# A change to a kernel

A Trainium2 kernel in raw Bass for eight cores. Each change is traced through the code before it is run; then its result is given, and at the end why.

## The inputs

From the reference program:

~~~python
kernel_name = 'mk_seq_postln_d1_jaxref_1024_76fb9e'
def setup_inputs(seed: int = 0):
    np.random.seed(seed)
    _w = jnp.asarray
    def _L0_attn_setup():
        import jax, jax.numpy as jnp
        import numpy as np
        N_HEADS = 16
        ROPE_BASE = 10000.0
        def _rope_tables(seq_len, d_head, dtype):
            inv_freq = 1.0 / ROPE_BASE ** (jnp.arange(0, d_head, 2, dtype=jnp.float32) / d_head)
            t = jnp.arange(seq_len, dtype=jnp.float32)
            freqs = t[:, None] * inv_freq[None, :]
            return (jnp.cos(freqs).astype(dtype), jnp.sin(freqs).astype(dtype))
        def _apply_rope(x, cos, sin):
            half = x.shape[-1] // 2
            x1, x2 = (x[..., :half], x[..., half:])
            return jnp.concatenate([x1 * cos - x2 * sin, x2 * cos + x1 * sin], axis=-1)
        key = jax.random.key(seed)
        k1, k2, k3 = jax.random.split(key, 3)
        d_model = 1024
        x = jax.random.normal(k1, (2, 2048, d_model), dtype=jnp.float32)
        w_qkv = jax.random.normal(k2, (d_model, 3 * d_model), dtype=jnp.float32) * d_model ** (-0.5)
        w_out = jax.random.normal(k3, (d_model, d_model), dtype=jnp.float32) * d_model ** (-0.5)
        return {'x': x, 'w_qkv': w_qkv, 'w_out': w_out}
    _L0_attn_in = _L0_attn_setup()
    def _L0_ffn_setup():
        import jax, jax.numpy as jnp
        import numpy as np
        HIDDEN = 1024
        INNER = 4096
        def _weight_quant(w):
            scale = 1.0 / jnp.clip(jnp.mean(jnp.abs(w)), 1e-05)
            wq = jnp.clip(jnp.round(w * scale), -1.0, 1.0) / scale
            return w + jax.lax.stop_gradient(wq - w)
        def _act_quant(x):
            scale = 127.0 / jnp.clip(jnp.max(jnp.abs(x), axis=-1, keepdims=True), 1e-05)
            xq = jnp.clip(jnp.round(x * scale), -128.0, 127.0) / scale
            return x + jax.lax.stop_gradient(xq - x)
        def _bitlinear(x, w):
            return jnp.einsum('bsi,oi->bso', _act_quant(x), _weight_quant(w))
        key = jax.random.key(seed)
        k0, k1, k2, k3 = jax.random.split(key, 4)
        x = jax.random.normal(k0, (4, 2048, HIDDEN), dtype=jnp.float32)
        w_gate = jax.random.normal(k1, (INNER, HIDDEN), dtype=jnp.float32) / np.sqrt(HIDDEN)
        w_up = jax.random.normal(k2, (INNER, HIDDEN), dtype=jnp.float32) / np.sqrt(HIDDEN)
        w_down = jax.random.normal(k3, (HIDDEN, INNER), dtype=jnp.float32) / np.sqrt(INNER)
        return {'x': x, 'w_gate': w_gate, 'w_up': w_up, 'w_down': w_down}
    _L0_ffn_in = _L0_ffn_setup()
    _d = {
        "L0_attn_x": _L0_attn_in["x"],
        "L0_attn_w_qkv": _L0_attn_in["w_qkv"],
        "L0_attn_w_out": _L0_attn_in["w_out"],
        "L0_ffn_w_gate": _L0_ffn_in["w_gate"],
        "L0_ffn_w_up": _L0_ffn_in["w_up"],
        "L0_ffn_w_down": _L0_ffn_in["w_down"],
    }
    _x0 = _d["L0_attn_x"]
    _d["L0_attn_x"] = jax.random.normal(jax.random.fold_in(jax.random.key(seed), 1), (8, 2048, 1024), dtype=_x0.dtype)
    del _x0
    return _d
~~~

## The kernel

This version passes the check below. Parts that the changes do not touch are left out, as marked.

~~~python
import contextlib
import numpy as np
import ml_dtypes
import concourse.bass as bass
import concourse.mybir as mybir
from concourse.bass_utils import run_bass_kernel_spmd
F32 = mybir.dt.float32
F16 = mybir.dt.float16
BF16 = mybir.dt.bfloat16
FP8 = mybir.dt.float8e4
AF = mybir.ActivationFunctionType
ALU = mybir.AluOpType
# ... lines 13 to 19 left out
NT = 16
# ... lines 21 to 28 left out
RND16 = 1536.0
# ... lines 30 to 43 left out
    def wait_ge(self, s, v):
        if self.fresh(s, v):
            self.e.wait_ge(s, v)
    def on(self, ins, s, v):
        if self.fresh(s, v):
            ins.wait_op(s, v, "sem-ge")
        return ins
# ... lines 51 to 61 left out
        self.xconv = {}
# ... lines 63 to 72 left out
    def at(self, table, k):
        return table.get(k, ())
# ... lines 75 to 239 left out
    for it in range(NIT):
# ... lines 241 to 301 left out
def build_program():
# ... lines 303 to 305 left out
    d_wqk = nc.dram_tensor("wqk", [8, 128, UN], F32, kind="ExternalInput").ap()
    d_wv = nc.dram_tensor("wv", [4, 128, UN], F32, kind="ExternalInput").ap()
    d_wo = nc.dram_tensor("wo", [4, 128, UN], F32, kind="ExternalInput").ap()
    d_wg = nc.dram_tensor("wg", [16, 128, UN], F32, kind="ExternalInput").ap()
    d_wu = nc.dram_tensor("wu", [16, 128, UN], F32, kind="ExternalInput").ap()
    d_wd = nc.dram_tensor("wd", [16, 128, UN], F32, kind="ExternalInput").ap()
    d_cst = nc.dram_tensor("cst", [128, NCST], F32, kind="ExternalInput").ap()
    d_pos = nc.dram_tensor("pos", [128, 512], F32, kind="ExternalInput").ap()
    d_ones = nc.dram_tensor("ones", [128, 128], F32, kind="ExternalInput").ap()
    d_out = nc.dram_tensor("out", [S, D], F32, kind="ExternalOutput").ap()
    d_tern = [nc.dram_tensor(f"tern{m}", [128, 16 * UN], FP8, kind="Internal").ap()
# ... lines 317 to 322 stand in the diff
    es = contextlib.ExitStack()
    with es:
        def sem(name):
            return es.enter_context(nc.semaphore(name))
        def sems(name, n):
            return [sem(f"{name}{i}") for i in range(n)]
        place = {"n": 0}
        def at(name, off, shape, dt):
            place["n"] += 1
            size = int(np.prod(shape[1:])) * mybir.dt.size(dt)
            assert SB0 + off + size <= SBEND, (off, shape)
            t = nc.alloc_sbuf_tensor_at(f"{name}_{place['n']}", [shape[0], int(np.prod(shape[1:]))],
                                        dt, offset=SB0 + off)
            v = t[:]
            if len(shape) == 3:
                v = v.rearrange("p (a b) -> p a b", a=shape[1])
            if len(shape) == 4:
                v = v.rearrange("p (a b c) -> p a b c", a=shape[1], b=shape[2])
            return v
        K = 1024
        cst = at("cst", 0, [128, NCST], F32)
        ones = at("ones", 320, [128, 128], F32)
        part = at("part", 832, [128, 3, 16], F32)
# ... lines 346 to 352 stand in the diff
        o_xT = O
        o_V = o_xT + 32 * K
        o_QK = o_V + 32 * K
        o_cs = o_QK + 24 * K
        o_E = o_cs + 8 * K
        o_LR = o_E + 10 * K
        o_ao = o_LR + 8 * K
        o_wqk = o_ao + 2 * K
        o_swp = o_wqk + 8 * K
        o_pb = o_swp + 8 * K
        o_ring = o_pb + 16 * K
# ... lines 364 to 368 left out
        EZ = at("E", o_E, [128, 6, 1024], BF16)
        E = [EZ[:, i, :].rearrange("p (a b) -> p a b", a=2) for i in range(5)]
        Lb = [at("Lb", o_E + (12 + i) * K, [128, 256], F32) for i in range(2)]
        Rb = [at("Rb", o_E + (14 + i) * K, [128, 256], F32) for i in range(2)]
        ao = [at("ao", o_ao + i * K, [128, 512], BF16) for i in range(2)]
        wqk = [at("wqk", o_wqk + i * 4 * K, [128, 8, 256], BF16) for i in range(2)]
        swp = [at("swp", o_swp + i * 4 * K, [128, S], BF16) for i in range(2)]
        wv = at("wv", o_pb, [128, 8, 1024], BF16)
        cmp_ = [at("cmp", o_pb + i * 4 * K, [128, UN], FP8) for i in range(2)]
        f8o = [at("f8o", o_pb + 8 * K + i * 2 * K, [128, UN], FP8) for i in range(4)]
# ... lines 379 to 402 stand in the diff
            return es.enter_context(nc.psum_tensor(name, [128, n * 512], F32))[:]
        SCB = [banks(f"sc_{i}", 2) for i in range(2)]
        AV = [banks(f"av_{i}") for i in range(2)]
        SU = banks("su")
        PJ = banks("pj")
        SC = [b.rearrange("p (a b) -> p a b", a=2) for b in SCB]
        VB = [SCB[i // 2][:, (i % 2) * 512:(i % 2 + 1) * 512] for i in range(4)]
        G = [SCB[0][:, i * 512:(i + 1) * 512] for i in range(2)]
        U = [SCB[1][:, i * 512:(i + 1) * 512] for i in range(2)]
        OP = PJ
# ... lines 413 to 419 left out
        s_ring = sems("ring_in", NR)
        s_rfree = sems("ring_taken", NR)
# ... lines 422 to 431 left out
        s_sw = sems("swap_in", 2)
# ... lines 433 to 437 left out
        s_ln = sem("sums_read")
        s_rb = sem("inverse")
        s_ao = sem("ao_ready")
        s_aost = sems("ao_stored", 2)
        s_tern = sem("tern_unit")
        s_ts = sems("tern_stored", 4)
# ... lines 444 to 450 left out
        s_w = sems("w_in", 8)
        s_aoin = sems("aot_in", 2)
        s_xin = sems("xt_in", 2)
# ... lines 454 to 459 left out
        s_y1st = sems("y1_stored", 2)
# ... lines 461 to 463 left out
        s_g = sem("gate_chunk")
        s_sg = sem("silu_done")
        s_u = sem("up_chunk")
        s_h = sem("h_chunk")
        s_gs = sem("gscale_ready")
        s_hs = sem("hscale_ready")
# ... lines 470 to 487 stand in the diff
        def ring_full(L):
            return s_ring[P.slot[L]], 16 * (P.ord[L] + 1)
# ... lines 490 to 493 left out
        def parts_of(s):
            c, j, kc = STEPS[s]
# ... lines 496 to 513 left out
        def col(t, i):
            k = (t % 5) * 36 + i
            return st[:, k:k + 1]
        def cols(t, i, n):
# ... lines 518 to 528 stand in the diff
            sy = Waits(e)
            def proj_mm(c, w, nb, bank, kc, a, z):
                return e.matmul(bank[a:z, :], wqk[c % 2][:, kc, w * 128 + a:w * 128 + z],
                                xT[:, kc, nb * 512:(nb + 1) * 512], start=(kc == 0), stop=(kc == 7))
# ... lines 533 to 543 left out
            for g in range(NV):
                if g in (0, 8, 16):
                    for p in {0: (0, 1), 8: (2, 3), 16: (4, 5, 6, 7)}[g]:
                        c, w, nb, b = group_of(p)
                        proj_first(p)
                        for kc in range(8):
                            ins = proj_mm(c, w, nb, (PJ, SU)[b], kc, 0, 128)
                        ins.then_inc(s_pj, 1)
# ... lines 552 to 558 left out
                for kc in range(8):
                    ins = e.matmul(VB[g % 4], xT[:, kc, tq * 128:(tq + 1) * 128],
                                   wv[:, kc, hf * 512:(hf + 1) * 512], start=(kc == 0), stop=(kc == 7))
                ins.then_inc(s_v, 1)
            def scores(s):
                c, j, kc = STEPS[s]
# ... lines 565 to 570 left out
                for k, lo, a in parts_of(s):
                    for hh in range(2):
                        p0 = hh * 64
                        ins = e.matmul(SC[s % 2][:, hh, a:a + 512 - lo],
# ... lines 575 to 577 left out
            def attend(q, what):
                c, j, kc = STEPS[q]
# ... lines 580 to 595 left out
                for k, lo, at_ in parts_of(q):
                    for d in (range(2) if what == 0 else (0,)):
                        for par in range(2):
                            bs = [b for b in (par, par + 2) if b * 128 >= lo]
                            for hh in range(2 if bs else 0):
# ... lines 601 to 619 left out
                                ins = e.matmul(out, lhs, src, start=k == 0 and d == 0, stop=end)
                if what == 1:
                    ins.then_inc(s_at, 1)
            def fill(f):
                p, kc = 8 + f // 8, f % 8
# ... lines 625 to 629 left out
                ins = proj_mm(c, w, nb, PJ, kc, 64, 128)
                if kc == 7:
                    ins.then_inc(s_pj, 1)
            def outproj(t, hf, cs):
# ... lines 634 to 641 left out
                for c in cs:
                    ins = e.matmul(OP, aot[t % 2][:, c, :], wo[:, c, hf * 512:(hf + 1) * 512],
# ... lines 644 to 647 left out
            late = []
            for it in range(NIT):
# ... lines 650 to 661 left out
                late = [q for q in qs[-1:] if STEPS[q][2] == 0]
# ... lines 663 to 673 left out
            def gate_up(t, n):
                i = 8 * t + n
                for what in range(2):
# ... lines 677 to 681 left out
                    elif what == 0:
                        sy.wait_ge(s_sg, i - 1)
                    else:
                        sy.wait_ge(s_h, i - 1)
                    for kc in range(8):
# ... lines 687 to 729 stand in the diff
            on = sy.on
            step = [0]
# ... lines 732 to 734 left out
            def cast(dst, L):
                on(e.activation(dst, ring[P.slot[L]].rearrange("p (a b) -> p a b", a=dst.shape[1]), AF.Copy),
# ... lines 737 to 754 left out
            def rstd_early(t):
                step[0] += 1
                on(e.activation(col(t, 14), col(t, 13), AF.Ln, bias=c_(5)), s_st1, t + 1).then_inc(s_ach, 1)
                on(e.activation(col(t, 15), col(t, 14), AF.Exp, scale=-0.5), s_ach, step[0]).then_inc(s_rs1, 1)
            def xquant(t):
                if t == 0:
                    sy.wait_ge(s_wo, 4)
                else:
                    sy.wait_ge(s_xr, 16 * t)
                on(e.activation(xq, y1[t % 2], AF.Identity, bias=c_(6), scale=col(t, 18)),
                   s_x1, t + 1).then_inc(s_xq, 1)
            for it in range(NIT):
# ... lines 767 to 778 left out
                for q in (2 * it - 2, 2 * it - 1):
                    if 0 <= q < NSTEP and is_last(q):
                        n = block_of(q)
                        on(e.activation(Lb[n % 2], SU[:, 0:256], AF.Ln), s_at, q + 1).then_inc(s_ln, 1)
                        if n >= 2:
                            sy.wait_ge(s_ao, n - 1)
                        on(e.activation(Rb[n % 2], Lb[n % 2], AF.Exp, scale=-1.0), s_ln, n + 1).then_inc(s_rb, 1)
# ... lines 786 to 793 left out
            def silu(t, n):
                i = 8 * t + n
                sy.wait_ge(s_gs, t + 1)
                if i >= 2:
                    sy.wait_ge(s_h, i - 1)
                on(e.activation(sg[n % 2], G[n % 2], AF.Silu, scale=col(t, 19)), s_g, i + 1).then_inc(s_sg, 1)
            def hquant(t, gs):
                for g in gs:
                    for n in (2 * g, 2 * g + 1):
                        sy.wait_ge(s_hs, t + 1)
                        if t:
                            sy.wait_ge(s_hst[g], 16 * t)
                        e.activation(hq[:, n, :], h[:, n, :], AF.Identity, bias=c_(6),
                                     scale=col(t, 32)).then_inc(s_hq, 1)
            def root1(t):
                on(e.activation(col(t, 14), col(t, 13), AF.Sqrt, bias=c_(5)), s_st1, t + 1).then_inc(s_rs1, 1)
# ... lines 810 to 834 stand in the diff
            on = sy.on
            ch = [0]
            def link(ins):
                ch[0] += 1
                return ins.then_inc(s_dch, 1)
            def chained(ins):
                return on(ins, s_dch, ch[0])
# ... lines 842 to 849 left out
            chained(e.tensor_scalar(tb[7], tb[6], PI_CL, -PI_CL, ALU.min, ALU.max)).then_inc(s_arg, 1)
            link(on(e.tensor_tensor(tb[3], tb[1], tb[1], ALU.mult), s_sin, 3))
            chained(e.tensor_scalar(tbb[2], tb[3], -2.0, 1.0, ALU.mult, ALU.add)).then_inc(s_cos, 1)
# ... lines 853 to 864 left out
            def unit(u, L):
# ... lines 866 to 872 left out
                kind, m, n = u
                if kind == "A":
                    ins = on(e.tensor_reduce(part[:, m, n:n + 1], ring[i], AXX, ALU.add,
# ... lines 876 to 889 left out
                on(e.tensor_scalar(cmp_[x % 2], ring[i], wsc[:, m * 4:m * 4 + 1], F8_STEP, ALU.mult, ALU.min,
                                   saturate=False), *ring_full(L)).then_inc(s_rfree[i], 1)
                if x >= 4:
                    sy.wait_ge(s_ts[x % 4], 16 * (x // 4))
                on(e.tensor_scalar(f8o[x % 4], cmp_[x % 2], -F8_STEP, 1.0 / F8_STEP, ALU.max, ALU.mult,
                                   saturate=False), *ring_used(L)).then_inc(s_tern, 1)
# ... lines 896 to 924 left out
            def opadd(t, hf):
                y = half(y1[t % 2], hf)
                sy.wait_ge(s_xin[t % 2], 16 * (t // 2 + 1))
                if t < 2:
                    sy.wait_ge(s_tern, 32)
                else:
                    sy.wait_ge(s_y1st[t % 2], 16 * (t // 2))
                    sy.wait_ge(s_xq, t - 1)
                on(e.tensor_tensor(y, OP, half(xt[t % 2], hf), ALU.add), s_op, 2 * t + hf + 1).then_inc(s_opr, 1)
                link(on(e.bn_stats(cols(t, 6 * hf, 6), y), s_opr, 2 * t + hf + 1))
                if hf == 1:
                    chained(e.bn_aggr(cols(t, 12, 2), cols(t, 0, 12))).then_inc(s_st1, 1)
            def scale1(t):
                y = y1[t % 2]
                on(e.tensor_scalar(y, y, col(t, 12), col(t, 15), ALU.subtract, ALU.mult),
                   *((s_rs1, t + 1) if t < 2 else (s_dch, inverse_at[t]))).then_inc(s_y1, 1)
                link(on(e.tensor_reduce(col(t, 16), y, AXX, ALU.max, apply_absolute_value=True), s_y1, t + 1))
                link(chained(e.tensor_scalar(col(t, 17), col(t, 16), 1e-5, 1.0 / 127.0, ALU.max, ALU.mult)))
                chained(e.reciprocal(col(t, 18), col(t, 17))).then_inc(s_x1, 1)
                e.tensor_tensor(col(t, 19), col(t, 17), gmean, ALU.mult)
                e.tensor_tensor(col(t, 20), col(t, 17), umean, ALU.mult).then_inc(s_gs, 1)
            def rstd(t):
                link(on(e.reciprocal(col(t, 15), col(t, 14)), s_rs1, t + 1))
                inverse_at[t] = ch[0]
            def xconv(t):
                if t >= 2:
                    sy.wait_ge(s_u, 8 * (t - 1))
                on(e.tensor_scalar(xqT[t % 2].rearrange("p a b -> p (a b)"), xraw.rearrange("p a b -> p (a b)"),
                                   -RND16, None, ALU.add), s_xr, 16 * (t + 1)).then_inc(s_xT, 1)
# ... lines 954 to 971 left out
            for it in range(NIT):
                for m in P.thr[it]:
                    threshold(m)
                for k in P.slots[it]:
# ... lines 976 to 993 stand in the diff
                if t:
                    sy.wait_ge(s_hq, 8 * (t - 1) + n + 1)
                on(e.tensor_tensor(h[:, n, :], U[n % 2], sg[n % 2], ALU.mult), s_u, i + 1).then_inc(s_h, 1)
                link(on(e.tensor_reduce(col(t, 21 + n), h[:, n, :], AXX, ALU.max, apply_absolute_value=True),
                        s_h, i + 1))
            def hscale(t):
                link(chained(e.tensor_reduce(col(t, 29), cols(t, 21, 8), AXX, ALU.max)))
                sy.wait_ge(s_gs, t + 1)
                link(chained(e.tensor_scalar(col(t, 30), col(t, 29), col(t, 20), 1e-5, ALU.mult, ALU.max)))
                link(chained(e.reciprocal(col(t, 31), col(t, 30))))
# ... lines 1004 to 1063 stand in the diff
            on = sy.on
            for k, s, v in ((1, s_sin, 2), (0, s_sin, 2), (2, s_cos, 1)):
                sy.wait_ge(s, v)
# ... lines 1067 to 1087 left out
            for it in range(NIT):
# ... lines 1089 to 1098 left out
                    on(e.affine_select(tri, tri, pat, ALU.is_ge, 0.0, base=0, channel_multiplier=-1),
                       s_exp, s + 1).then_inc(s_mask, 1)
# ... lines 1101 to 1106 stand in the diff
            e.dma_start(out=cst, in_=d_cst).then_inc(s_cst, 16)
            e.dma_start(out=tb[0], in_=d_pos).then_inc(s_pos, 16)
            e.dma_start(out=ones, in_=d_ones).then_inc(s_one, 16)
            def load(L):
                i = P.slot[L]
                u = P.loads[L]
                src = {"qk": d_wqk, "x": d_xu, "v": d_wv, "wo": d_wo}.get(u[0])
                src = src[u[1]] if u[0] != "A" and u[0] != "B" else (d_wg, d_wu, d_wd)[u[1]][u[2]]
                if P.ord[L]:
                    sy.wait_ge(s_rfree[i], P.ord[L])
                e.dma_start(out=ring[i], in_=src).then_inc(s_ring[i], 16)
# ... lines 1118 to 1121 left out
            def store_ao(n):
                c, j = n // 4, n % 4
                sy.wait_ge(s_ao, n + 1)
# ... lines 1125 to 1139 left out
            def load_tile(t):
# ... lines 1141 to 1151 left out
                last = 28 + t // 4
# ... lines 1153 to 1159 left out
            def store_y1(t):
                sy.wait_ge(s_y1, t + 1)
                e.dma_start(out=d_y1[t], in_=y1[t % 2]).then_inc(s_y1st[t % 2], 16)
            def turn_x(t):
                sy.wait_ge(s_xq, t + 1)
                if t:
                    sy.wait_ge(s_xT, t)
                e.dma_start_transpose(out=xraw, in_=xq).then_inc(s_xr, 16)
# ... lines 1168 to 1192 left out
            for it in range(NIT):
                for k in P.slots[it]:
# ... lines 1195 to 1268 stand in the diff
    per = UN // cols
    a = w.reshape(kk // 128 // per, per, 128, nn // cols, cols)
# ... lines 1271 to 1310 left out
~~~

## The check

Each version is built for the chip and then run in the instruction-level simulator with its race detector on. The run must end, and the outputs must be finite and agree with the reference within bounds. A version can fail by a data race, a semaphore race, a deadlock, NaN or inf, wrong values, a read of memory that it has not written, or a refusal by the build. The simulator fills memory that was never written with NaN and refuses most reads of bytes that still belong to an earlier tile. The race detector takes semaphore waits and drains, with what follows from them, as order. Queue order serves between TensorE's matmuls and transposes, except in the row-tile case below; on another engine it does not order a compute instruction's write after an earlier compute instruction's read, whatever the distance. It also counts as data races, when nothing orders them, two engines on one PSUM bank and 32-partition quadrant, reads included; two matmuls from different row tiles of one tiling mode into one bank and quadrant; and two Pool instructions in which different Q7 cores both read or both write the same 16 partitions, the cores being counted from each operand's start partition. A wait on an engine's compute instruction covers its earlier compute instructions. Most reads of SBUF or PSUM bytes last written under another tensor's name are refused, padding included.

## Change 1, to the kernel above

~~~diff
--- before.py
+++ after.py
@@ -317,6 +317,7 @@
               for m in range(2)]
     d_aor = nc.dram_tensor("aor", [NP, 128, S], BF16, kind="Internal").ap()
     d_hq = nc.dram_tensor("hqs", [NT, 128, INNER], F16, kind="Internal").ap()
+    d_td = nc.dram_tensor("tds", [8, 128, 7 * 1024], FP8, kind="Internal").ap()
     d_y1 = nc.dram_tensor("y1s", [NT, 128, D], F32, kind="Internal").ap()
     d_tab = nc.dram_tensor("tab", [3, 32, S], BF16, kind="Internal").ap()
     P = plan_phase1()
@@ -346,7 +347,8 @@
         wsc = at("wsc", 1024, [128, 16], F32)
         tiny = at("tiny", 1088, [128, 64], F32)
         dsc = at("dsc", 64, [128, NT], F32)
-        st2 = at("st2", 128, [128, 40], F32)
+        st2 = at("st2", 2208 + 204 * 1024, [128, 80], F32)
+        ndsc = at("ndsc", 2208 + 204 * 1024 + 320, [128, NT], F32)
         st = at("st", 1344, [128, 180], F32)
         onesb = at("onesb", 2080, [128, 32], BF16)
         O = 2208
@@ -379,24 +381,24 @@
         ring = [at("ring", o_ring + i * 8 * K, [128, UN], F32) for i in range(NR)]
         tb = [at("tb", o_E + i * 2 * K, [128, 512], F32) for i in range(8)]
         tbb = [at("tbb", o_E + (16 + i) * K, [128, 512], BF16) for i in range(3)]
+        o_tail = o_ring + 32 * K
         TG = at("TG", o_xT, [128, 8, 4096], FP8)
-        TD = at("TD", o_V, [128, 32, 1024], FP8)
         TU = at("TU", o_ring, [128, 8, 4096], FP8)
         wo = at("wo", o_wqk, [128, 8, 1024], BF16)
+        TS = [at("TS", o_V + i * 8 * K, [128, 16, 512], FP8) for i in range(3)]
+        tdst = [at("tdst", o_V + i * 9 * K, [128, 9 * 1024], FP8) for i in range(2)]
+        hq = at("hq", o_V + 24 * K, [128, 8, 512], F16)
         h = at("h", o_QK, [128, 8, 512], F32)
-        y2 = at("y2", o_QK + 16 * K, [128, 1024], F32)
         xqT = [at("xqT", o_cs + i * 2 * K, [128, 8, 128], BF16) for i in range(2)]
         sg = [at("sg", o_cs + 4 * K + i * K, [128, 512], BF16) for i in range(2)]
-        hq = at("hq", o_E, [128, 8, 512], F16)
-        hqT = at("hqT", o_LR, [128, 32, 128], BF16)
+        AQ = [[at("AQ", o + i * 4 * K, [128, 16, 128], F16) for i in range(n)] for o, n in ((o_E, 5), (o_xT, 7))]
+        AQ[0] += [at("AQ", o_tail + (16 + 4 * i) * K, [128, 16, 128], F16) for i in range(2)]
         y1 = [at("y1", o_pb + i * 4 * K, [128, 1024], F32) for i in range(2)]
-        yr = [at("yr", o_pb + (2 + i) * 4 * K, [128, 1024], F32) for i in range(2)]
-        o_tail = o_ring + 32 * K
+        yr = [[at("yr", o + i * 4 * K, [128, 1024], F32) for i in range(2)] for o in (o_QK + 16 * K, o_pb + 8 * K)]
         xt = [at("xt", o_tail + i * 8 * K, [128, 1024], F32) for i in range(2)]
         aot = [at("aot", o_tail + 4 * K + i * 8 * K, [128, 8, 128], BF16) for i in range(2)]
         xq = at("xq", o_tail + 6 * K, [128, 1024], F16)
         xraw = at("xraw", o_tail + 14 * K, [128, 8, 128], F16)
-        hraw = at("hraw", o_tail + 16 * K, [128, 32, 128], F16)
         dstg = [at("dstg", o_tail + 16 * K, [128, UN], F32), at("dstg", o_LR, [128, UN], F32)]
         dcmp = [at("dcmp", o_QK + 16 * K + i * 2 * K, [128, UN], FP8) for i in range(2)]
         def banks(name, n=1):
@@ -470,18 +472,20 @@
         s_hq = sem("hq_chunk")
         s_hst = sems("hq_stored", 4)
         s_hr = sems("h_turned", 4)
-        s_hT = sem("hqT_quarter")
-        s_dn = sem("down_quarter")
-        s_dh = sem("down_half")
-        s_ev = sem("down_read")
-        s_yr = sems("yr_in", 2)
+        s_A = sem("a_operand")
+        s_prod = sem("product")
+        s_ts_in = sems("t_in", 3)
+        s_wa = sem("product_read")
+        s_yr = sems("yr_in", 4)
         s_st2 = sem("stats2")
         s_rt2 = sem("root2")
         s_o = sem("out_ready")
-        s_ot = sem("out_stored")
+        s_ot = sems("out_stored", 2)
         s_ds = sems("dstg_in", 2)
         s_dc = sem("dcmp_done")
         s_td = sem("td_unit")
+        s_comb = sem("td_combined")
+        s_tdst = sems("td_stored", 2)
         NV = 32
         LASTAT = NSTEP
         gmean, umean, dmean = wsc[:, 2:3], wsc[:, 6:7], wsc[:, 10:11]
@@ -518,11 +522,35 @@
             k = (t % 5) * 36 + i
             return st[:, k:k + n]
         def cols2(t, i, n):
-            k = (t % 2) * 20 + i
+            k = (t % 4) * 20 + i
             return st2[:, k:k + n]
         def half(ap, hf):
             return ap[:, hf * 512:(hf + 1) * 512]
         LAGD = 4
+        NPAIR = NT // 2
+        SLOT_OF = (2, 3, 1, 0, 5, 6, 4)
+        A_OF = (0, 3, 4, 5, 1, 2, 6)
+        A_NEED = (1, 2, 5, 6, 7, 9, 8)
+        GOES = (((0, 1, 1), (1, 1, 1)), ((0, 0, 1), (1, 0, 1)), ((0, 0, 1), (1, 1, 1)), ((0, 0, -1), (0, 1, 1)),
+                ((0, 0, 1),), ((1, 0, 1), (1, 1, -1)), ((1, 1, 1),))
+        READS = [sum(len(g) for g in GOES[:k]) for k in range(8)]
+        S_BANKS = (AV[0], AV[1], SU)
+        def before_read(k, y):
+            n = 0
+            for i in range(k):
+                for j, g in enumerate(GOES[i]):
+                    if g[:2] == y:
+                        n = READS[i] + j + 1
+            return n
+        def prods_after(t, n):
+            p = (t - LAGD) // 2
+            if t < LAGD or n % 2 == 0:
+                return []
+            if t == LAGD:
+                return {3: [(0, 0)], 5: [(0, 1)], 7: [(0, 2), (0, 3)]}.get(n, [])
+            if t % 2 == 0:
+                return [(p, n // 2)]
+            return [(p, 4 + n // 2)] if n < 7 else []
         block = es.enter_context(nc.Block())
         @block.tensor
         def _(e):
@@ -687,43 +715,32 @@
                         ins = e.matmul(bank[n % 2], xqT[t % 2][:, kc, :], W[:, n, kc * 512:(kc + 1) * 512],
                                        start=(kc == 0), stop=(kc == 7))
                     ins.then_inc((s_g, s_u)[what], 1)
-            def down(t, dst, last):
-                order = [(kc, hf) for kc in range(32) for hf in range(2)]
-                if last:
-                    order = [(kc, hf) for hf in range(2) for kc in range(32)]
-                for kc, hf in order:
-                    if kc == 0:
-                        if t == 0:
-                            sy.wait_ge(s_ao, 32)
-                        elif t < NT - LAGD:
-                            sy.wait_ge(s_ev, 2 * (t - 1) + hf + 1)
-                        elif t == NT - LAGD:
-                            sy.wait_ge(s_sg, 8 * NT)
-                        else:
-                            sy.wait_ge(s_ev, 2 * (t - 2) + hf + 1)
-                    if kc % 8 == 0:
-                        sy.wait_ge(s_hT, 4 * t + kc // 8 + 1)
-                    if kc % 2 == 0:
-                        sy.wait_ge(s_td, kc // 2 + 1)
-                    ins = e.matmul(dst[hf], hqT[:, kc, :], TD[:, kc, hf * 512:(hf + 1) * 512],
-                                   start=(kc == 0), stop=(kc == 31))
-                    if kc % 8 == 7 and hf == 1:
-                        ins.then_inc(s_dn, 1)
-                    elif kc == 31:
-                        ins.then_inc(s_dh, 1)
-            for t in range(NT + LAGD):
-                td = t - LAGD
-                if t < NT:
-                    if t + 2 < NT:
-                        outproj(t + 2, 0, range(8))
-                    for n in range(8):
-                        gate_up(t, n)
-                        if n == 1 and t + 2 < NT:
-                            outproj(t + 2, 1, range(8))
-                    if td >= 0:
-                        down(td, AV, False)
+            def product(p, k):
+                y = 7 * p + k
+                sy.wait_ge(s_A, 9 * p + A_NEED[k])
+                sy.wait_ge(s_ts_in[y % 3], 16 * (y // 3 + 1))
+                if y < 2:
+                    sy.wait_ge(s_ao, 32)
+                elif y == 2:
+                    sy.wait_ge(s_ln, 32)
                 else:
-                    down(td, AV if (t - NT) % 2 else G, td == NT - 1)
+                    sy.wait_ge(s_wa, READS[7] * ((y - 3) // 7) + READS[(y - 3) % 7 + 1])
+                for kc in range(16):
+                    ins = e.matmul(S_BANKS[y % 3], AQ[p // 7][A_OF[k]][:, kc, :], TS[y % 3][:, kc, :],
+                                   start=(kc == 0), stop=(kc == 15))
+                ins.then_inc(s_prod, 1)
+            for t in range(NT):
+                if t + 2 < NT:
+                    outproj(t + 2, 0, range(8))
+                for n in range(8):
+                    gate_up(t, n)
+                    if n == 1 and t + 2 < NT:
+                        outproj(t + 2, 1, range(8))
+                    for p, k in prods_after(t, n):
+                        product(p, k)
+            for p in (NPAIR - 2, NPAIR - 1):
+                for k in range(7):
+                    product(p, k)
         @block.scalar
         def _(e):
             sy = Waits(e)
@@ -810,25 +827,21 @@
             def root2(t):
                 on(e.activation(cols2(t, 14, 1), cols2(t, 13, 1), AF.Sqrt, bias=c_(5)),
                    s_st2, t + 1).then_inc(s_rt2, 1)
-            for t in range(NT + LAGD):
-                td = t - LAGD
-                if t < NT:
-                    for n in range(8):
-                        if 0 < t <= LAGD and n in (1, 2, 3):
-                            hquant(t - 1, [n])
-                        silu(t, n)
-                        if n == 1 and 1 <= t <= LAGD and t + 1 < NT:
-                            xquant(t + 1)
-                        if n == 3 and td >= 1:
-                            root2(td - 1)
-                        if n == 7 and t + 2 < NT:
-                            root1(t + 2)
-                            if t >= LAGD:
-                                xquant(t + 2)
-                    hquant(t, [0] if t < LAGD else range(4))
-                else:
-                    root2(td - 1)
-            root2(NT - 1)
+            for t in range(NT):
+                for n in range(8):
+                    if t > 0 and t != LAGD and n in (1, 2, 3):
+                        hquant(t - 1, [n])
+                    silu(t, n)
+                    if n == 1 and 1 <= t and t + 1 < NT:
+                        xquant(t + 1)
+                    if t > LAGD and t % 2 and n in (3, 7):
+                        root2(t - LAGD - 1 + n // 7)
+                    if n == 7 and t + 2 < NT:
+                        root1(t + 2)
+                hquant(t, range(4) if t == LAGD - 1 else [0])
+            hquant(NT - 1, [1, 2, 3])
+            for t in range(NT - LAGD, NT):
+                root2(t)
         @block.vector
         def _(e):
             sy = Waits(e)
@@ -976,18 +989,23 @@
                     run_slot(k)
             for k in P.tail:
                 run_slot(k)
-            def dunit(i, first):
-                k = i % 2
+            def dunit(x, first):
+                k, i, late = x % 2, x // 2, x % 2
                 if first:
-                    if i >= 2:
-                        sy.wait_ge(s_td, i - 1)
+                    if x >= 2:
+                        sy.wait_ge(s_td, x - 1)
                     on(e.tensor_scalar(dcmp[k], dstg[k], wsc[:, 8:9], F8_STEP, ALU.mult, ALU.min, saturate=False),
-                       s_ds[k], 16 * (i // 2 + 1)).then_inc(s_dc, 1)
+                       s_ds[k], 16 * (x // 2 + 1)).then_inc(s_dc, 1)
                 else:
                     sy.wait_ge(s_at, NSTEP)
-                    on(e.tensor_scalar(TD[:, 2 * i:2 * i + 2, :].rearrange("p a b -> p (a b)"), dcmp[k],
+                    if i >= 2:
+                        sy.wait_ge(s_tdst[i % 2], 16 * (i // 2))
+                        sy.wait_ge(s_comb, 5 * (i - 1))
+                    out = tdst[i % 2].rearrange("p (s k c) -> p k s c", s=9, k=2)
+                    out = out[:, :, 0:2, :] if late else out[:, :, 7:9, :]
+                    on(e.tensor_scalar(out, dcmp[k].rearrange("p (k s c) -> p k s c", k=2, s=2),
                                        -F8_STEP, 1.0 / F8_STEP, ALU.max, ALU.mult, saturate=False),
-                       s_dc, i + 1).then_inc(s_td, 1)
+                       s_dc, x + 1).then_inc(s_td, 1)
             def hchunk(t, n):
                 i = 8 * t + n
                 sy.wait_ge(s_sg, i + 1)
@@ -1004,60 +1022,147 @@
                 chained(e.tensor_scalar(col(t, 32), col(t, 31), col(t, 20), 127.0, ALU.mult,
                                         ALU.mult)).then_inc(s_hs, 1)
                 link(e.tensor_scalar(dsc[:, t:t + 1], col(t, 30), dmean, 1.0 / 127.0, ALU.mult, ALU.mult))
-            def hconv(t, g):
-                if t:
-                    sy.wait_ge(s_dn, 4 * (t - 1) + g + 1)
-                on(e.tensor_scalar(hqT[:, g * 8:(g + 1) * 8, :].rearrange("p a b -> p (a b)"),
-                                   hraw[:, g * 8:(g + 1) * 8, :].rearrange("p a b -> p (a b)"), -RND16, None,
-                                   ALU.add), s_hr[g], 16 * (t + 1)).then_inc(s_hT, 1)
-            def evac(t, src):
-                sy.wait_ge(s_yr[t % 2], 16 * (t // 2 + 1))
-                if t:
-                    sy.wait_ge(s_ot, 32 * t)
-                for hf in range(2):
-                    on(e.scalar_tensor_tensor(half(y2, hf), src[hf], dsc[:, t:t + 1], half(yr[t % 2], hf),
-                                              ALU.mult, ALU.add),
-                       *((s_dh, t + 1) if hf == 0 else (s_dn, 4 * t + 4))).then_inc(s_ev, 1)
-                    link(on(e.bn_stats(cols2(t, 6 * hf, 6), half(y2, hf)), s_ev, 2 * t + hf + 1))
+                link(e.tensor_scalar(ndsc[:, t:t + 1], col(t, 30), dmean, -1.0 / 127.0, ALU.mult, ALU.mult))
+            def flat(ap):
+                return ap.rearrange("p a b -> p (a b)")
+            def to_int(p, i):
+                A = flat(AQ[p // 7][i])
+                on(e.tensor_scalar(A, A, -RND16, None, ALU.add), s_hr[i], 32 * (p + 1)).then_inc(s_A, 1)
+            def mix(p, k):
+                a, b, c, d, x5, x6, x7 = [flat(A) for A in AQ[p // 7]]
+                if k in (2, 3, 6) and p in range(1, 7):
+                    sy.wait_ge(s_prod, 7 * (p - 1) + k + 1)
+                if k == 2:
+                    ins = on(e.tensor_tensor(x5, a, d, ALU.add), s_A, 9 * p + 2)
+                elif k == 3:
+                    ins = on(e.tensor_tensor(x6, a, b, ALU.add), s_A, 9 * p + 3)
+                elif k == 4:
+                    ins = on(e.tensor_tensor(b, b, d, ALU.subtract), s_A, 9 * p + 6)
+                elif k == 6:
+                    ins = on(e.tensor_tensor(x7, c, a, ALU.subtract), s_A, 9 * p + 4)
+                else:
+                    ins = on(e.tensor_tensor(c, c, d, ALU.add), s_A, 9 * p + 8)
+                ins.then_inc(s_A, 1)
+            def read(p, k):
+                for i, (tok, hf, sign) in enumerate(GOES[k]):
+                    t = 2 * p + tok
+                    y = half(yr[p % 2][tok], hf)
+                    sy.wait_ge(s_yr[2 * (p % 2) + tok], 16 * (p // 2 + 1))
+                    b = before_read(k, (tok, hf))
+                    if b:
+                        sy.wait_ge(s_wa, READS[7] * p + b)
+                    on(e.scalar_tensor_tensor(y, S_BANKS[(7 * p + k) % 3], (dsc if sign > 0 else ndsc)[:, t:t + 1], y,
+                                              ALU.mult, ALU.add), s_prod, 7 * p + k + 1).then_inc(s_wa, 1)
+                for i, (tok, hf, sign) in enumerate(GOES[k]):
+                    if not any((tok, hf) == g[:2] for m in range(k + 1, 7) for g in GOES[m]):
+                        t = 2 * p + tok
+                        link(on(e.bn_stats(cols2(t, 6 * hf, 6), half(yr[p % 2][tok], hf)),
+                                s_wa, READS[7] * p + READS[k] + i + 1))
+            def stats2(t):
                 chained(e.bn_aggr(cols2(t, 12, 2), cols2(t, 0, 12))).then_inc(s_st2, 1)
             def norm2(t):
+                y = yr[t // 2 % 2][t % 2]
                 link(on(e.reciprocal(cols2(t, 15, 1), cols2(t, 14, 1)), s_rt2, t + 1))
                 for hf in range(2):
-                    chained(e.tensor_scalar(half(y2, hf), half(y2, hf), cols2(t, 12, 1), cols2(t, 15, 1),
+                    chained(e.tensor_scalar(half(y, hf), half(y, hf), cols2(t, 12, 1), cols2(t, 15, 1),
                                             ALU.subtract, ALU.mult)).then_inc(s_o, 1)
-            for t in range(NT + LAGD):
-                td = t - LAGD
-                if t < NT:
-                    if t + 2 < NT:
+            for t in range(NT):
+                p = (t - LAGD) // 2
+                for n in range(8):
+                    if n == 0 and t + 2 < NT:
                         opadd(t + 2, 0)
-                    for n in range(8):
-                        hchunk(t, n)
-                        if n == 0 and 1 <= t <= LAGD and t + 1 < NT:
-                            scale1(t + 1)
-                        if t < LAGD:
-                            dunit(4 * t + n // 2, n % 2 == 0)
-                        if n == 1 and t + 2 < NT:
-                            opadd(t + 2, 1)
-                        if td >= 0 and n % 2 == 0:
-                            hconv(td, n // 2)
-                        if n == 3 and td >= 1:
-                            norm2(td - 1)
-                        if n == 5 and t + 1 < NT:
-                            xconv(t + 1)
-                        if n == 7 and t + 2 < NT:
-                            rstd(t + 2)
-                            if t >= LAGD:
-                                scale1(t + 2)
-                    hscale(t)
-                    if td >= 0 and t + 1 < NT:
-                        evac(td, AV)
-                else:
-                    for g in range(4):
-                        hconv(td, g)
-                    evac(td - 1, G if td - 1 in (NT - LAGD, NT - LAGD + 2) else AV)
-                    norm2(td - 1)
-            evac(NT - 1, AV)
-            norm2(NT - 1)
+                    hchunk(t, n)
+                    if n == 0 and 1 <= t and t + 1 < NT:
+                        scale1(t + 1)
+                    if t < LAGD:
+                        dunit(4 * t + n // 2, n % 2 == 0)
+                    if n == 1 and t + 2 < NT:
+                        opadd(t + 2, 1)
+                    if t >= LAGD and t % 2 == 0:
+                        m = n - 2 if t == LAGD else n
+                        if m == 0:
+                            to_int(p, 0)
+                            to_int(p, 3)
+                        elif m == 1:
+                            to_int(p, 1)
+                            to_int(p, 2)
+                        elif m == 2:
+                            read(p, 0)
+                            mix(p, 2)
+                        elif m == 3:
+                            mix(p, 3)
+                        elif m == 4:
+                            read(p, 1)
+                            mix(p, 4)
+                        elif m == 5:
+                            mix(p, 6)
+                        elif m == 6:
+                            read(p, 2)
+                        elif m == 7:
+                            mix(p, 5)
+                        if t > LAGD and n == 0:
+                            norm2(t - LAGD - 1)
+                    elif t >= LAGD:
+                        if n == 0:
+                            if p == 0:
+                                read(p, 2)
+                                mix(p, 5)
+                            read(p, 3)
+                        elif n == 2:
+                            read(p, 4)
+                            stats2(2 * p)
+                        elif n == 4:
+                            read(p, 5)
+                            norm2(2 * p)
+                        elif n == 6:
+                            read(p, 6)
+                            stats2(2 * p + 1)
+                        elif n == 7 and t == NT - 1:
+                            to_int(p + 1, 0)
+                            to_int(p + 1, 3)
+                    if n == 5 and t + 1 < NT:
+                        xconv(t + 1)
+                    if n == 7 and t + 2 < NT:
+                        rstd(t + 2)
+                hscale(t)
+            a, z = NPAIR - 2, NPAIR - 1
+            to_int(a, 1)
+            to_int(a, 2)
+            mix(a, 2)
+            mix(a, 3)
+            norm2(2 * a - 1)
+            read(a, 0)
+            mix(a, 4)
+            mix(a, 6)
+            read(a, 1)
+            mix(a, 5)
+            read(a, 2)
+            to_int(z, 0)
+            read(a, 3)
+            read(a, 4)
+            stats2(2 * a)
+            to_int(z, 3)
+            to_int(z, 1)
+            to_int(z, 2)
+            mix(z, 2)
+            read(a, 5)
+            norm2(2 * a)
+            mix(z, 3)
+            read(a, 6)
+            stats2(2 * a + 1)
+            mix(z, 4)
+            mix(z, 6)
+            read(z, 0)
+            mix(z, 5)
+            norm2(2 * a + 1)
+            for k in range(1, 5):
+                read(z, k)
+            stats2(2 * z)
+            norm2(2 * z)
+            read(z, 5)
+            read(z, 6)
+            stats2(2 * z + 1)
+            norm2(2 * z + 1)
         @block.gpsimd
         def _(e):
             sy = Waits(e)
@@ -1101,6 +1206,14 @@
                 for k in P.slots[it]:
                     for c, w, hh in P.at(P.swap, k):
                         swap(c, w, hh)
+            for i in range(8):
+                B21, B22, X1, X3, X4, X6, X7, B11, B12 = [tdst[i % 2][:, s * 1024:(s + 1) * 1024] for s in range(9)]
+                sy.wait_ge(s_td, 2 * i + 2)
+                e.tensor_tensor(X1, B11, B22, ALU.add, saturate=False).then_inc(s_comb, 1)
+                e.tensor_tensor(X3, B12, B22, ALU.subtract, saturate=False).then_inc(s_comb, 1)
+                e.tensor_tensor(X4, B21, B11, ALU.subtract, saturate=False).then_inc(s_comb, 1)
+                e.tensor_tensor(X6, B11, B12, ALU.add, saturate=False).then_inc(s_comb, 1)
+                e.tensor_tensor(X7, B21, B22, ALU.add, saturate=False).then_inc(s_comb, 1)
         @block.sync
         def _(e):
             sy = Waits(e)
@@ -1195,74 +1308,122 @@
                     run_slot(k)
             for k in P.tail:
                 run_slot(k)
-            def dload(i):
-                if i >= 2:
-                    sy.wait_ge(s_dc, i - 1)
-                elif i == 1:
+            def dload(x):
+                if x >= 2:
+                    sy.wait_ge(s_dc, x - 1)
+                elif x == 1:
                     sy.wait_ge(s_ao, 32)
                 else:
                     sy.wait_ge(s_wo, 4)
-                e.dma_start(out=dstg[i % 2], in_=d_wd[i]).then_inc(s_ds[i % 2], 16)
+                e.dma_start(out=dstg[x % 2], in_=d_wd[x // 2 + 8 * (x % 2)]).then_inc(s_ds[x % 2], 16)
+            def store_td(i):
+                sy.wait_ge(s_comb, 5 * i + 5)
+                e.dma_start(out=d_td[i], in_=tdst[i % 2][:, 1024:8 * 1024]).then_inc(s_tdst[i % 2], 16)
+            def load_ts(y):
+                for i in range(2):
+                    sy.wait_ge(s_tdst[i], 64)
+                if y >= 3:
+                    sy.wait_ge(s_prod, y - 2)
+                e.dma_start(out=TS[y % 3].rearrange("p (i b) c -> p i (b c)", i=8),
+                            in_=d_td.rearrange("i p (s c) -> p s i c", s=7)[:, SLOT_OF[y % 7]]
+                            ).then_inc(s_ts_in[y % 3], 16)
             def store_hq(t, g):
                 sy.wait_ge(s_hq, 8 * t + 2 * g + 2)
                 e.dma_start(out=d_hq[t][:, g * 1024:(g + 1) * 1024],
                             in_=hq[:, 2 * g:2 * g + 2, :].rearrange("p a b -> p (a b)")).then_inc(s_hst[g], 16)
-            def turn_h(t, g):
-                sy.wait_ge(s_hst[g], 16 * (t + 1))
-                if t:
-                    sy.wait_ge(s_hT, 4 * (t - 1) + g + 1)
-                else:
-                    sy.wait_ge(s_dc, 15)
-                e.dma_start_transpose(out=hraw[:, g * 8:(g + 1) * 8, :],
-                                      in_=d_hq[t][:, g * 1024:(g + 1) * 1024]).then_inc(s_hr[g], 16)
-            def load_yr(t):
-                sy.wait_ge(s_y1st[t % 2], 16 * (t // 2 + 1))
-                if t >= 2:
-                    sy.wait_ge(s_ev, 2 * (t - 2) + 2)
-                e.dma_start(out=yr[t % 2], in_=d_y1[t]).then_inc(s_yr[t % 2], 16)
+            def turn_h(p, i):
+                t = 2 * p + i // 2
+                for g in (2 * (i % 2), 2 * (i % 2) + 1):
+                    sy.wait_ge(s_hst[g], 16 * (t + 1))
+                    if p == 0:
+                        sy.wait_ge(s_dc, 16)
+                    elif p < 7:
+                        sy.wait_ge(s_prod, 7 * (p - 1) + A_OF.index(i) + 1)
+                        sy.wait_ge(s_A, 9 * p)
+                    else:
+                        sy.wait_ge(s_g, 8 * NT)
+                    e.dma_start_transpose(out=AQ[p // 7][i][:, 8 * (g % 2):8 * (g % 2) + 8, :],
+                                          in_=d_hq[t][:, g * 1024:(g + 1) * 1024]).then_inc(s_hr[i], 16)
+            def load_yr(p):
+                for tok in range(2):
+                    t = 2 * p + tok
+                    sy.wait_ge(s_y1st[t % 2], 16 * (t // 2 + 1))
+                    if p >= 2:
+                        sy.wait_ge(s_ot[p % 2], 64 * (p // 2))
+                    else:
+                        sy.wait_ge(s_td, 16)
+                    e.dma_start(out=yr[p % 2][tok], in_=d_y1[t]).then_inc(s_yr[2 * (p % 2) + tok], 16)
             def store_out(t):
                 for hf in range(2):
                     sy.wait_ge(s_o, 2 * t + hf + 1)
                     e.dma_start(out=d_out[t * 128:(t + 1) * 128, hf * 512:(hf + 1) * 512],
-                                in_=half(y2, hf)).then_inc(s_ot, 16)
+                                in_=half(yr[t // 2 % 2][t % 2], hf)).then_inc(s_ot[t // 2 % 2], 16)
             dload(0)
             dload(1)
-            for t in range(NT + LAGD):
-                td = t - LAGD
-                if t < NT:
-                    if td >= 0:
-                        load_yr(td)
-                    for n in range(8):
-                        if 0 < t <= LAGD and n in (1, 2, 3):
-                            store_hq(t - 1, n)
-                        if n == 0 and 1 <= t <= LAGD and t + 1 < NT:
-                            store_y1(t + 1)
-                        if n == 1 and 1 <= t <= LAGD and t + 1 < NT:
-                            turn_x(t + 1)
-                        if t < LAGD and n % 2 == 0 and 4 * t + n // 2 + 2 < 16:
-                            dload(4 * t + n // 2 + 2)
-                        if n == 1 and t + 4 < NT:
-                            load_tile(t + 4)
-                        if td >= 0 and n % 2 == 0 and td + 1 < NT:
-                            turn_h(td + 1, n // 2)
-                        if n == 3 and td >= 1:
-                            store_out(td - 1)
-                        if n == 7 and t >= LAGD and t + 2 < NT:
-                            store_y1(t + 2)
-                            turn_x(t + 2)
-                    if t == LAGD - 1:
-                        for g in range(4):
-                            turn_h(0, g)
-                    for g in ([0] if t < LAGD else range(4)):
+            for t in range(NT):
+                p = (t - LAGD) // 2
+                for n in range(8):
+                    if t > 0 and t != LAGD and n in (1, 2, 3):
+                        store_hq(t - 1, n)
+                    if n == 0 and 1 <= t and t + 1 < NT:
+                        store_y1(t + 1)
+                    if n == 1 and 1 <= t and t + 1 < NT:
+                        turn_x(t + 1)
+                    if t < LAGD and n % 2 == 0 and 4 * t + n // 2 + 2 < 16:
+                        dload(4 * t + n // 2 + 2)
+                    if n == 1 and t + 4 < NT:
+                        load_tile(t + 4)
+                    if t < LAGD and n in (2, 6) and 2 * t + n // 4 >= 1:
+                        store_td(2 * t + n // 4 - 1)
+                    if t == LAGD and n == 0:
+                        load_yr(0)
+                        store_td(7)
+                        for y in range(3):
+                            load_ts(y)
+                    for q, k in prods_after(t, n - 1) if n else prods_after(t - 1, 7):
+                        load_ts(7 * q + k + 3)
+                    if t > LAGD and t % 2:
+                        if n == 0:
+                            turn_h(p + 1, 0)
+                            turn_h(p + 1, 3)
+                        elif n == 3:
+                            load_yr(p + 1)
+                            turn_h(p + 1, 1)
+                        elif n == 5:
+                            turn_h(p + 1, 2)
+                        elif n == 6:
+                            store_out(2 * p)
+                    elif t > LAGD and n == 1:
+                        store_out(2 * p - 1)
+                if t == LAGD - 1:
+                    for g in range(4):
                         store_hq(t, g)
-                else:
-                    load_yr(td)
-                    for g in range(4):
-                        if td + 1 < NT:
-                            turn_h(td + 1, g)
-                    store_out(td - 1)
-            store_out(NT - 1)
-            e.wait_ge(s_ot, 32 * NT)
+                    for i in (0, 3, 1, 2):
+                        turn_h(0, i)
+                elif t < NT - 1:
+                    store_hq(t, 0)
+            a, z = NPAIR - 2, NPAIR - 1
+            store_hq(NT - 1, 0)
+            turn_h(z, 0)
+            turn_h(z, 1)
+            for n in range(1, 4):
+                store_hq(NT - 1, n)
+            turn_h(z, 3)
+            turn_h(z, 2)
+            load_ts(7 * a + 3)
+            load_ts(7 * a + 4)
+            store_out(2 * a - 1)
+            load_yr(z)
+            for y in range(7 * a + 5, 7 * NPAIR):
+                load_ts(y)
+                if y == 7 * z:
+                    store_out(2 * a)
+                elif y == 7 * z + 4:
+                    store_out(2 * a + 1)
+            store_out(2 * z)
+            store_out(2 * z + 1)
+            for i in range(2):
+                e.wait_ge(s_ot[i], 32 * NPAIR)
     return nc
 def _units(w, cols):
     kk, nn = w.shape
~~~

### Trace

1. Hunks in order.
- DRAM `d_td` [8,128,7168] FP8 is added.
- `st2` grows to 80 columns and moves to 2208+204K; `ndsc` is new.
- `TD`, `hqT`, `hraw` and `y2` go. `TS`×3, `tdst`×2 and `hq` sit at o_V, `AQ[0]` at o_E and o_tail+16K, `AQ[1]` at o_xT, and `yr` at o_QK+16K and o_pb+8K.
- Semaphores `s_A`, `s_prod`, `s_ts_in`, `s_wa`, `s_comb`, `s_tdst` are new; `s_yr` becomes four and `s_ot` two.
- Tables: seven products per tile pair.
- PE `down` becomes `product`, on AV[0], AV[1], SU.
- ScalarE: `hquant`, `xquant`, `root2` move.
- VectorE: `dunit`, `to_int`, `mix`, `read`, new tail.
- Pool: five FP8 sums per unit.
- Sync: `store_td`, `load_ts`, `turn_h`, `load_yr`, `store_out`, new tail.

2. Is the algebra right? With a,b,c,d = A11,A12,A21,A22, `A_OF = (0,3,4,5,1,2,6)` gives a, d, a+d, a+b, b−d, c+d, c−a. The stored slots are B22,X1,X3,X4,X6,X7,B11, and `SLOT_OF` picks B12−B22, B21−B11, B11+B22, B22, B21+B22, B11, B11+B12. `GOES` yields C12=M3+M5, C21=M4+M2, C11=M4+M1−M5+M7 and C22=M3+M1−M2+M6. That is Strassen. Scales apply per output token in `read`, so mixing tokens in A is linear. Integers up to ±254 are exact in F16, and ±2 in FP8.

3. Layout. `dload(x)` fetches `d_wd[x // 2 + 8 * (x % 2)]`, so odd x is the second half of K; `late` goes to slots 0:2 (B21,B22), else 7:9. `TS` kc = 2i+k matches AQ's 16 blocks. Shapes [128,8,1024] agree on both sides of `load_ts`.

4. Space. The blocks up to o_ring total 148K, the ring part 32K, the tail 24K: 204K after O. The new end is 2208+208896+384 = 211488 bytes. The Trainium skill's SBUF page calls about 208 KiB usable, leaving about 1,300. SB0 and SBEND are in left-out lines, so this stays a small risk.

5. Are A operands ready? `s_A` rises per pair as to_int 0,3,1,2, then mix 2,3,4,6,5. `A_NEED = (1, 2, 5, 6, 7, 9, 8)` matches. mix 4 overwrites b after `9 * p + 6` (mix 3 has read b). mix 5 overwrites c after 9p+8 (mix 6 has read c). x5, x6, x7 wait `s_prod` of the previous pair. DMA overwrites of a to d wait the product and `s_A >= 9 * p`. Closed for p<7.

6. Pair 7 uses `AQ[1]` over TG. Its `turn_h` waits `s_g, 8 * NT`, 128, which is the last gate chunk; TG is dead. The mixes follow those transposes through `s_hr`. No data race on these bytes.

7. PSUM. Product y≥3 waits for all reads of y−3: y=3 needs 2, y=9 needs 9, and y=10 needs 12+READS[1]=14, matching read(1,0) after pair 0. In that middle check y=9 was misread: (9−3)%7+1 = 7, so READS[7]=12. It still covers product 6's reads. y=0,1 wait `s_ao` 32 and y=2 waits `s_ln` 32, the last old readers. Accumulations into one half wait `before_read`. Closed.

8. tdst reuse. dunit x=4 (i=2) waits `s_tdst[0]` 16 and `s_comb` 5; store_td(0) is issued at sync t=0, n=6, after Pool sees `s_td` 2, from VectorE n=1 and n=3. No cycle. `load_ts` overlays tdst after both `s_tdst` reach 64 (four stores each). hq's old V bytes: ScalarE waits `s_hs`, after VectorE's dunit waited `s_at, NSTEP`. Closed.

9. yr and out. load_yr(0) over dcmp waits `s_td` 16. Later pairs wait `s_ot[p % 2]` 64·(p//2), two tiles × two halves × 16. The final 256 per semaphore is right. `st2` at t%4 holds 20 columns each, and bn_stats runs after the last term of each half.

10. Deadlock? At t=4 VectorE converts at n=2,3, PE runs product 0 after n=3, and VectorE reads it at n=4. At t=5 product 4 needs `s_A` 7, done at t=4 n=6. In the tail, load_ts(49) waits `s_prod` 47, then store_out(12) needs norm2(12) after read(6,5), product y=47, already loaded. store_out(13) follows load_ts(53), and norm2(13) needs only product 49. It drains.

11. Semaphore sharing. `s_ts_in[y%3]`: load y+3 waits product y. `s_tdst`, `s_ds`, `s_yr`: each next increment follows the consumer. `s_hr[i]` gets two DMAs per pair, and VectorE waits `32 * (p + 1)`. For p<7 `sy.wait_ge(s_A, 9 * p)` proves VectorE passed its previous wait. For p=7 only `s_g` 128 and `s_hst` stand. Can turn_h(7,i) raise `s_hr[i]` before to_int(6,i)'s wait for 224 is met?

12. i=0 and i=3: to_int(6,0) and (6,3) run at t=15, n=7, before `hscale(15)`. Sync's store_hq(15,0) waits `s_hq` 122, which needs ScalarE's hquant(15) and hence `s_hs` 16. So turn_h(7,0) and turn_h(7,3) come after those waits. Closed.

13. i=1: `to_int(a, 1)` is VectorE's first instruction after hscale(15). Sync issues turn_h(6,1) at t=15 n=3, then, after store_hq(15,0), `turn_h(z, 1)`. That one waits `s_hst[2]`, `s_hst[3]` ≥ 240 (tile 14's stores) and `s_g` 128. Neither follows from to_int(6,1), and sync never waits for turn_h(6,1) to complete. So the two transposes of pair 6 and the two of pair 7 may be in flight on `s_hr[1]`: 192 + one from pair 6 + one from pair 7 = 224 meets the wait with half of b not landed. i=2 is the same: store_hq(15,1..3) depend only on ScalarE, after `s_hs` 16, not on to_int(6,2).

14. Does the shared sync queue order them? The Trainium skill's DMA page says completion is not FIFO per issuing engine, and that two DMAs in flight on one semaphore can pass a wait early. The wait can therefore be met by different increments.

15. Pool sums are FP8 over all partitions from start 0, with reads and writes in distinct slots; no core overlap. Builder support for FP8 with `saturate=False` on Pool is not shown.

16. Weighing: algebra, buffers, banks and progress close. What remains is `s_hr[1]` and `s_hr[2]`, where pair 7's transposes skip the `s_A` wait that pairs 1 to 6 have. It is an ordering fault present in the program, though actual bad timing is only possible, since turn_h(6,1) is issued long before. A semaphore race is the forecast, with space or a pass as the alternatives.

Verdict before the run: it fails with a semaphore race (chance of passing: 36 in 100).

### Result

The version failed with a semaphore race.

~~~text
SemaphoreRace: SP (I-13718) increments semaphore 186:h_turned1 from 224 to 240 and is not ordered after DVE (I-12429)'s wait for it >= 224, which can be met by SP (I-13696) (incremented it to 208), SP (I-13697) (incremented it to 224) and also by SP (I-13697) (incremented it to 224) and this update: on hardware the wait may pass after either.
~~~

## Trying a fix

Step 13 found it: I-13696 and I-13697 are turn_h(6,1)'s transposes (208, 224), I-13718 is turn_h(7,1)'s first (240), I-12429 is to_int(6,1)'s wait. Pair 7 needs order after pair 6's four to_int waits; s_A 9 * 6 + 4 = 58 gives it, including h_turned2.

~~~diff
--- before.py
+++ after.py
@@ -1343,4 +1343,5 @@
                     else:
                         sy.wait_ge(s_g, 8 * NT)
+                        sy.wait_ge(s_A, 9 * p - 5)
                     e.dma_start_transpose(out=AQ[p // 7][i][:, 8 * (g % 2):8 * (g % 2) + 8, :],
                                           in_=d_hq[t][:, g * 1024:(g + 1) * 1024]).then_inc(s_hr[i], 16)
~~~

With p = 7 the value is 58, reached by to_int(6,2), which follows to_int(6,1) on VectorE. Both need only pair 6's transposes, queued at t = 15, n = 3 and 5, so sync cannot close a cycle by waiting there. The patch adds no bytes or increments. The remaining risk is a fault later in the tail, over pair 7's buffers or left-out lines, which the first report hid; counts and progress recount cleanly. Chance of passing: 83 in 100.

The patched version passed the check.

The run confirms that ordering pair 7's transposes behind VectorE's pair 6 waits cures the race; the patched version was not run on a chip. Of pair 6's four to_int waits, step 12 already orders those for i=0 and i=3; only i=1 and i=2 lacked the order. The wait stands before `turn_h(z, 0)` too, so that transpose and the stores `store_hq(NT - 1, n)` for n = 1 to 3 queue behind `to_int(a, 2)`.

## Why change 1 failed

The rule is that an increment which a wait did not count, and with which the wait could be met in place of one that it counted, must be ordered after the wait, or after the increments that it counted. Before the change, `turn_h` had that order in every tile after the first: `sy.wait_ge(s_hT, 4 * (t - 1) + g + 1)` followed `hconv`'s own wait on `s_hr[g]`.

A chip could be harmed (not run): the Trainium skill's DMA page says completion is not FIFO per issuing engine, and that two DMAs in flight on one semaphore let a wait pass early on trn2, so `to_int` could convert stale halves of A. The early issue of pair 6's transposes should leave little room for it; that is inferred, not measured.

The trace in hindsight. Step 13 decided it, and step 12 rightly clears i=0 and i=3, because `store_hq(15,0)` waits for `s_hq` 122, which follows `s_hs` 16. One false number: step 7, "y=9 needs 9"; `READS[(9-3)%7+1]` is `READS[7]`, 12, which the step corrects itself. Step 9's "Later pairs wait `s_ot[p % 2]`" holds only from pair 2 on: `load_yr(1)` waits for `s_td` 16. The 224, 128 and 211488 recount. Step 4 left `SBEND` unseen and step 15 left FP8 on Pool open; the patched version, which keeps both, settles them for the build and simulator. Step 13's second fault, on `s_hr[2]`, has no message of its own; the patched version's wait for 58 covers it as well, so no run tested it alone.

To carry over. When one branch of a DMA loop swaps its wait on the consumer for a wait on something else, check that the consumer's last wait on the shared completion semaphore is still ordered before the new increments, or that these come after the increments which that wait counted, or give that branch its own semaphore.
